# A change to a kernel

A Trainium2 kernel in Tile for eight cores. Each change is traced through the code before it is run; then its result is given, and at the end why.

## The inputs

From the reference program:

~~~python
kernel_name = 'mk_perceiver_d1_seqx_r4_9e3074'
~~~

The reference program's inputs, by name, type and shape, before any split over the cores:

~~~text
x: bfloat16 [4, 256, 256]
ctx_512: bfloat16 [4, 4096, 128]
L0_xattn_Wq: bfloat16 [256, 256]
L0_xattn_Wkv: bfloat16 [512, 128]
L0_xattn_Wo: bfloat16 [256, 256]
L0_attn_in_proj_w: bfloat16 [1024, 256]
L0_attn_conv_w: bfloat16 [512, 1, 4]
L0_attn_conv_b: bfloat16 [512]
L0_attn_x_proj_w: bfloat16 [48, 512]
L0_attn_dt_proj_w: bfloat16 [512, 16]
L0_attn_dt_proj_b: bfloat16 [512]
L0_attn_A_log: bfloat16 [512, 16]
L0_attn_D: bfloat16 [512]
L0_attn_out_proj_w: bfloat16 [256, 512]
L0_ffn_w_gate: bfloat16 [1024, 256]
L0_ffn_w_up: bfloat16 [1024, 256]
L0_ffn_w_down: bfloat16 [256, 1024]
~~~

## The kernel

This version passes the check below.

~~~python
from contextlib import ExitStack
import concourse.bass as bass
from concourse import mybir
from concourse.replica_groups import get_hbm_peer
AF = mybir.ActivationFunctionType
OP = mybir.AluOpType
AX = mybir.AxisListType
BF = mybir.dt.bfloat16
F32 = mybir.dt.float32
MAGIC = 12582912.0
EPS = 1e-5
PAIR = ("core_a", "core_b")
def input_shard_spec():
    return {
        "x": (PAIR, None, None),
        "ctx_512": (PAIR, None, None),
        "L0_xattn_Wq": ("hbm", None),
    }
def kernel(tc, ins, outs):
    with ExitStack() as es:
        _kernel(tc, ins, outs, es)
def _kernel(tc, ins, outs, es):
    nc = tc.nc
    V, S, G, PE = nc.vector, nc.scalar, nc.gpsimd, nc.tensor
    out = outs[0]
    CH = [128, 128]
    NCH = len(CH)
    OFF = [sum(CH[:c]) for c in range(NCH)]
    const = es.enter_context(tc.sbuf_pool(name="const", bufs=1))
    work = es.enter_context(tc.sbuf_pool(name="work", bufs=2))
    pacc = es.enter_context(tc.psum_pool(name="pacc", bufs=1))
    pm = es.enter_context(tc.psum_pool(name="pm", bufs=2))
    pw = es.enter_context(tc.psum_pool(name="pw", bufs=1))
    def ct(shape, dt, name):
        return const.tile(shape, dt, name=name)
    def ps(shape, dt=F32):
        return pm.tile(shape, dt, name="m", tag="m")
    def psw(shape, dt=F32):
        return pw.tile(shape, dt, name="w", tag="w")
    orecv = [ct([128, 2, CH[c]], BF, f"orecv{c}") for c in range(NCH)]
    precv = [ct([128, 256], BF, f"precv{c}") for c in range(NCH)]
    gath = [ct([CH[c] // 2, 8, 256], BF, f"gath{c}") for c in range(NCH)]
    fw = ct([128, 8, 768], BF, "fw")
    wgat = ct([128, 8, 4], F32, "wgat")
    cc = es.enter_context(
        tc.collective(
            replica_groups=[list(range(8))],
            shared_outs=[t[:] for t in orecv + precv + gath + [fw, wgat]],
            sems=3 * NCH + 2,
        )
    )
    x_sb = ct([128, 2, 256], BF, "x_sb")
    ctx_sb = ct([128, 32, 128], BF, "ctx_sb")
    wq_sb = ct([128, 256], BF, "wq_sb")
    wkv_sb = ct([128, 2, 128], BF, "wkv_sb")
    ctx_v = ins["ctx_512"][:, :, :].rearrange("b (p j) l -> p (b j) l", p=128)
    xv = ins["x"][:, :, :].rearrange("b (i p) d -> p (b i) d", p=128)
    nc.sync.dma_start(out=x_sb[:], in_=xv)
    nc.scalar.dma_start(out=ctx_sb[:, 0:4], in_=ctx_v[:, 0:4])
    nc.scalar.dma_start(out=wq_sb[:], in_=ins["L0_xattn_Wq"][:, :])
    spid = nc.sync.partition_id()
    hh = spid % 2
    ho = 1 - hh
    for w in range(2):
        nc.sync.dma_start(out=wkv_sb[:, w], in_=ins["L0_xattn_Wkv"][bass.ds(hh * 128 + 256 * w, 128), :])
    nc.sync.dma_start(out=ctx_sb[:, 4:12], in_=ctx_v[:, 4:12])
    nc.sync.dma_start(out=ctx_sb[:, 12:20], in_=ctx_v[:, 12:20])
    nc.sync.dma_start(out=ctx_sb[:, 20:32], in_=ctx_v[:, 20:32])
    S.preload_act_table_set("natural_log_exp_and_others")
    vpid = nc.vector.partition_id() % 2
    wo_sb = ct([128, 2, 2, 128], BF, "wo_sb")
    wip_sb = ct([128, 6, 256], BF, "wip_sb")
    cw_sb = ct([128, 4, 4], BF, "cw_sb")
    cbrow = ct([128, 512], BF, "cbrow")
    V.memset(cbrow[:], 0.0)
    xpw_sb = ct([48, 512], BF, "xpw_sb")
    dtw_sb = ct([128, 2, 16], BF, "dtw_sb")
    dtbrow = ct([128, 256], BF, "dtbrow")
    V.memset(dtbrow[:], 0.0)
    alog_sb = ct([128, 2, 16], BF, "alog_sb")
    dvec = ct([128, 2], BF, "dvec")
    wout_sb = ct([128, 2, 256], BF, "wout_sb")
    wsl = ct([128, 3, 256], BF, "wsl")
    wo = ins["L0_xattn_Wo"][:, :].rearrange("(k p) h -> p k h", p=128)
    ipw = ins["L0_attn_in_proj_w"]
    cw = ins["L0_attn_conv_w"]
    cb = ins["L0_attn_conv_b"]
    xpw = ins["L0_attn_x_proj_w"]
    for q, h in ((0, hh), (1, ho)):
        nc.sync.dma_start(
            out=wip_sb[:, 2 * q : 2 * q + 2, :],
            in_=ipw[bass.ds(h * 256, 256), :].rearrange("(k p) d -> p k d", p=128),
        )
        nc.sync.dma_start(
            out=cw_sb[:, 2 * q : 2 * q + 2, :],
            in_=cw[bass.ds(h * 256, 256), :, :].rearrange("(k p) o j -> p k (o j)", p=128),
        )
        nc.sync.dma_start(out=wo_sb[:, :, q, :], in_=wo[:, :, bass.ds(h * 128, 128)])
        nc.sync.dma_start(out=cbrow[0:1, q * 256 : q * 256 + 256], in_=cb[None, bass.ds(h * 256, 256)])
        nc.sync.dma_start(out=xpw_sb[:, q * 256 : q * 256 + 256], in_=xpw[:, bass.ds(h * 256, 256)])
    nc.sync.dma_start(
        out=wip_sb[:, 4:6, :], in_=ipw[bass.ds(hh * 256 + 512, 256), :].rearrange("(k p) d -> p k d", p=128)
    )
    nc.sync.dma_start(
        out=dtw_sb[:], in_=ins["L0_attn_dt_proj_w"][bass.ds(hh * 256, 256), :].rearrange("(k p) r -> p k r", p=128)
    )
    nc.sync.dma_start(out=dtbrow[0:1, :], in_=ins["L0_attn_dt_proj_b"][None, bass.ds(hh * 256, 256)])
    nc.sync.dma_start(
        out=alog_sb[:], in_=ins["L0_attn_A_log"][bass.ds(hh * 256, 256), :].rearrange("(k p) r -> p k r", p=128)
    )
    nc.sync.dma_start(
        out=dvec[:], in_=ins["L0_attn_D"][bass.ds(hh * 256, 256)].rearrange("(k p) -> p k", p=128)
    )
    nc.sync.dma_start(
        out=wout_sb[:],
        in_=ins["L0_attn_out_proj_w"][:, bass.ds(hh * 256, 256)].rearrange("(k p) e -> p k e", p=128),
    )
    fww = [ins["L0_ffn_w_gate"], ins["L0_ffn_w_up"], ins["L0_ffn_w_down"]]
    for i in range(2):
        nc.sync.dma_start(out=wsl[:, i], in_=fww[i][bass.ds(spid * 128, 128), :])
    nc.sync.dma_start(out=wsl[:, 2].rearrange("p (k i) -> p k i", k=2),
                      in_=fww[2][:, bass.ds(spid * 128, 128)].rearrange("(k p) i -> p k i", p=128))
    ident = ct([128, 128], BF, "ident")
    V.memset(ident[:], 0.0)
    G.affine_select(out=ident[:], in_=ident[:], compare_op=OP.not_equal, fill=1.0, base=0,
                    pattern=[[-1, 128]], channel_multiplier=1)
    m8 = ct([128, 8], F32, "m8")
    qmask = ct([128, 4], F32, "qmask")
    V.memset(m8[:], 1.0)
    G.affine_select(out=m8[:], in_=m8[:], compare_op=OP.is_ge, fill=0.0, base=0,
                    pattern=[[-16, 8]], channel_multiplier=1)
    G.affine_select(out=m8[:], in_=m8[:], compare_op=OP.is_ge, fill=0.0, base=15,
                    pattern=[[16, 8]], channel_multiplier=-1)
    vaug = ct([128, 32, 8, 32], BF, "vaug")
    lastG = None
    for j in range(0, 32, 4):
        lastG = G.memset(vaug[:, j : j + 4, :, 16:32], 1.0)
    def transpose_to(dst, srcs, copy_eng=None, pool=None):
        n = len(srcs)
        p = srcs[0].shape[0]
        f = srcs[0].shape[1]
        t = (pool or ps)([128, n, p], BF)
        for k, s in enumerate(srcs):
            PE.transpose(t[:f, k, :], s, ident[:p, :p])
        if copy_eng is S:
            S.copy(dst, t[:f])
        else:
            V.tensor_copy(dst, t[:f])
    st = ct([128, 2, 6], F32, "st")
    mv = ct([128, 2, 2], F32, "mv")
    lv = ct([128, 2], F32, "lv")
    rs = ct([128, 2], F32, "rs")
    xn0 = ct([128, 2, 256], BF, "xn0")
    xcent = ct([128, 2, 256], BF, "xcent")
    wqT = ct([128, 2, 128], BF, "wqT")
    wkvT = ct([128, 2, 128], BF, "wkvT")
    x0T = ct([128, 2, 256], BF, "x0T")
    qbd = [ct([128, 4, CH[c]], BF, f"qbd{c}") for c in range(NCH)]
    def norm_x(i):
        V.tensor_scalar(xn0[:, i], x_sb[:, i], mv[:, i, 0:1], rs[:, i : i + 1], OP.subtract, OP.mult)
    def ln_x(i, norm=True):
        V.bn_stats(out=st[:, i], in_=x_sb[:, i])
        V.bn_aggr(out=mv[:, i], in_=st[:, i])
        S.activation(lv[:, i : i + 1], mv[:, i, 1:2], AF.Ln, bias=EPS)
        S.activation(rs[:, i : i + 1], lv[:, i : i + 1], AF.Exp, scale=-0.5)
        if norm:
            norm_x(i)
    def q_tr(i):
        transpose_to(x0T[:, :, i * 128 : i * 128 + 128], [xn0[:, i, 0:128], xn0[:, i, 128:256]])
    def q_mm(i):
        qps = ps([128, 128])
        for k in range(2):
            PE.matmul(qps[:], lhsT=wqT[:, k], rhs=x0T[:, k, i * 128 : i * 128 + 128], start=(k == 0), stop=(k == 1))
        last = None
        for c in range(NCH):
            if OFF[c] // 128 != i:
                continue
            o = OFF[c] % 128
            for g in range(4):
                src, m = qps[:, o : o + CH[c]], qmask[:, g : g + 1]
                if g >= 2 and i == 0:
                    S.mul(qbd[c][:, g], src, m)
                else:
                    last = V.tensor_scalar(qbd[c][:, g], src, m, None, OP.mult)
        return last
    kT = ct([128, 32, 128], BF, "kT")
    cTs = {}
    def kv_tr(g, eng=None):
        cT = work.tile([128, 4, 128], BF, name="cT")
        transpose_to(cT[:], [ctx_sb[:, j] for j in range(4 * g, 4 * g + 4)], eng)
        cTs[g] = cT
    def k_mm(g, split=False):
        cT = cTs[g]
        kp = ps([128, 4, 128])
        PE.matmul(kp[:].rearrange("p a b -> p (a b)"), lhsT=wkvT[:, 0], rhs=cT[:].rearrange("p a b -> p (a b)"),
                  start=True, stop=True)
        if split:
            S.copy(kT[:, 4 * g : 4 * g + 2], kp[:, 0:2])
            V.tensor_copy(kT[:, 4 * g + 2 : 4 * g + 4], kp[:, 2:4])
        else:
            V.tensor_copy(kT[:, 4 * g : 4 * g + 4], kp[:])
    def v_mm(g):
        cT = cTs.pop(g)
        vp = ps([128, 4, 128])
        for j in range(4):
            PE.matmul(vp[:, j], lhsT=cT[:, j], rhs=wkvT[:, 1], start=True, stop=True)
        return V.tensor_copy(vaug[:, 4 * g : 4 * g + 4, :, 0:16], vp[:].rearrange("p j (h d) -> p j h d", d=16))
    def spin(dst, n, w=512, behind=None):
        for _ in range(n):
            m = PE.matmul(dst[:, 0:w], lhsT=warm[:, 0:128], rhs=warm[:, 0:w], start=True, stop=True)
            if behind is not None:
                queue_behind(m, behind)
    with tc.manual_schedule(engines={mybir.EngineType.PE, mybir.EngineType.Activation, mybir.EngineType.DVE}):
        warm = ct([128, 512], BF, "warm")
        V.memset(warm[:], 0.0)
        wps = ps([128, 512])
        spin(wps, 6)
        ln_x(0)
        kv_tr(0)
        transpose_to(wqT[:], [wq_sb[:, 0:128], wq_sb[:, 128:256]], S)
        V.tensor_tensor(qmask[:], m8[:, 0:4], m8[:, 4:8], OP.add)
        spin(wps, 1, 256)
        q_tr(0)
        transpose_to(wkvT[:], [wkv_sb[:, 0], wkv_sb[:, 1]], S)
        q_mm(0)
        spin(wps, 1, 256)
        k_mm(0, True)
        spin(wps, 1, 512)
    hooks = {}
    def queue_behind(ins, first):
        tc.add_manual_dep(ins.ins, first.ins.name,
                          mybir.DependencyInfo(mybir.DependencyClass.NoSync, mybir.DependencyReason.DATA))
    accs = [None] * NCH
    def attention(c, pS, with_kv):
        T = CH[c]
        nk = 128 // T
        ns = 32 // nk
        acc = pacc.tile([128, 2, T], F32, name="acc", tag="acc")
        accs[c] = acc
        ptile = {}
        def scores(i):
            s = pS.tile([128, 2, nk, 4 * T], F32, name="s", tag="s")
            for kk in range(nk):
                for rg in range(2):
                    r = slice(64 * rg, 64 * rg + 64)
                    PE.matmul(s[:, rg, kk], lhsT=kT[r, i * nk + kk], rhs=qbd[c][r].rearrange("p g t -> p (g t)"),
                              start=True, stop=True)
            p = work.tile([128, 2, nk, 4, T], BF, name="p", tag="p", bufs=4)
            e = S.activation(p[:].rearrange("p a k g t -> p a (k g t)"), s[:].rearrange("p a k f -> p a (k f)"),
                             AF.Exp, scale=0.25)
            if i == 3:
                hooks.setdefault("s", e)
            ptile[i] = p
        def pv(i):
            p = ptile.pop(i)
            for kk in range(nk):
                j = i * nk + kk
                for rg in range(2):
                    for g in range(4):
                        hooks["pv"] = PE.matmul(acc[32 * g : 32 * g + 32, rg], lhsT=vaug[:, j, 4 * rg + g], rhs=p[:, rg, kk, g],
                                  start=(j == 0 and rg == 0), stop=(j == 31), tile_position=(0, 32 * g),
                                  skip_group_check=True)
        for i in range(0, ns + 2, 2):
            if i:
                yield
            g = i // 4
            for d in range(2):
                if i + d < ns:
                    scores(i + d)
            if with_kv and i < ns:
                if i % 4 == 0:
                    if i == 0:
                        v_mm(0)
                    if g < 7:
                        kv_tr(g + 1)
                        k_mm(g + 1)
                elif g < 7:
                    hooks.setdefault("v", v_mm(g + 1))
            for d in range(2):
                if i >= 2:
                    pv(i - 2 + d)
        yield
    W = {}
    def prep_mamba():
        def tr(dst, srcs):
            transpose_to(dst, srcs, None, psw)
        anat = ct([128, 2, 16], F32, "anat")
        queue_behind(S.activation(anat[:], alog_sb[:], AF.Exp), hooks["s"])
        W["anat"] = anat
        ln_x(1)
        yield
        q_tr(1)
        q_mm(1)
        yield
        for i in range(2):
            G.tensor_scalar(xcent[:, i], x_sb[:, i], mv[:, i, 0:1], 1.0, OP.subtract, OP.mult)
        wop = ct([128, 2, 2, 8, 32], BF, "wop")
        V.memset(wop[:], 0.0)
        for k in range(2):
            V.tensor_copy(wop[:, k, :, :, 0:16], wo_sb[:, k].rearrange("p q (h d) -> p q h d", d=16))
        woT = ct([128, 4, 2, 128], BF, "woT")
        for k in range(2):
            tr(woT[:, :, k],
                         [wop[:, k, q, 4 * s : 4 * s + 4].rearrange("p h e -> p (h e)")
                          for q in range(2) for s in range(2)])
            yield
        woTc = ct([128, 4, 256], BF, "woTc")
        wsum = ct([128, 4], F32, "wsum")
        V.tensor_reduce(wsum[:], woT[:].rearrange("p s k d -> p s (k d)"), AX.X, OP.add)
        V.tensor_scalar(wsum[:], wsum[:], -1.0 / 256.0, None, OP.mult)
        for s in range(4):
            V.tensor_scalar(woTc[:, s], woT[:, s].rearrange("p k d -> p (k d)"), wsum[:, s : s + 1], None, OP.add)
        W["woT"], W["woTc"] = woT, woTc
        yield
        wcT = ct([128, 2, 4, 4, 128], BF, "wcT")
        wzT = ct([128, 2, 2, 128], BF, "wzT")
        cwf = ct([128, 4, 4], F32, "cwf")
        V.tensor_copy(cwf[:], cw_sb[:])
        for b in range(4):
            wt = work.tile([128, 4, 256], BF, name="wt")
            for j in range(4):
                V.tensor_scalar(wt[:, j], wip_sb[:, b], cwf[:, b, j : j + 1], None, OP.mult)
            for k in range(2):
                tr(wcT[:, k, b], [wt[:, j, k * 128 : k * 128 + 128] for j in range(4)])
                yield
        for b in range(2):
            tr(wzT[:, :, b], [wip_sb[:, 4 + b, k * 128 : k * 128 + 128] for k in range(2)])
        W["wcT"], W["wzT"] = wcT, wzT
        yield
        ones48 = ct([48, 128], BF, "ones48")
        G.memset(ones48[:], 1.0)
        selB = ct([48, 2, 8, 16], BF, "selB")
        for w in range(2):
            G.affine_select(out=selB[:, w], in_=ones48[:].rearrange("p (r n) -> p r n", n=16),
                            compare_op=OP.is_equal, fill=0.0, base=-16 - 16 * w,
                            pattern=[[0, 8], [-1, 16]], channel_multiplier=1)
        dtwT = ct([16, 2, 128], BF, "dtwT")
        tr(dtwT[:], [dtw_sb[:, b] for b in range(2)])
        wbc = ct([128, 4, 2, 128], BF, "wbc")
        wdt = ct([128, 4, 256], BF, "wdt")
        for k in range(4):
            pb = psw([128, 2, 256])
            PE.matmul(pb[:, 0], lhsT=xpw_sb[:, k * 128 : k * 128 + 128],
                      rhs=selB[:].rearrange("p w r n -> p (w r n)"), start=True, stop=True)
            PE.matmul(pb[:, 1], lhsT=xpw_sb[0:16, k * 128 : k * 128 + 128],
                      rhs=dtwT[:].rearrange("p b e -> p (b e)"), start=True, stop=True)
            V.tensor_copy(wbc[:, k].rearrange("p w c -> p (w c)"), pb[:, 0])
            V.tensor_copy(wdt[:, k], pb[:, 1])
            if k % 2:
                yield
        W["wbc"], W["wdt"] = wbc, wdt
        onesr = work.tile([128, 2048], BF, name="raw", tag="raw", bufs=2)
        G.memset(onesr[:], 1.0)
        sel1 = ct([128, 16, 8, 16], BF, "sel1")
        G.affine_select(out=sel1[:], in_=onesr[:].rearrange("p (g e n) -> p g e n", g=16, e=8),
                        compare_op=OP.is_equal, fill=0.0, base=0,
                        pattern=[[-8, 16], [-1, 8], [0, 16]], channel_multiplier=1)
        selT = ct([128, 16, 128], BF, "selT")
        G.affine_select(out=selT[:], in_=onesr[:].rearrange("p (g e) -> p g e", g=16),
                        compare_op=OP.is_ge, fill=0.0, base=0,
                        pattern=[[128, 16], [-16, 128]], channel_multiplier=1)
        G.affine_select(out=selT[:], in_=selT[:], compare_op=OP.is_ge, fill=0.0, base=15,
                        pattern=[[-128, 16], [16, 128]], channel_multiplier=-1)
        anat = W["anat"]
        aneg = ct([128, 2, 16], BF, "aneg")
        V.tensor_scalar(aneg[:], anat[:], -1.0, None, OP.mult)
        selA = ct([128, 2, 16, 8, 16], BF, "selA")
        for b in range(2):
            G.tensor_tensor(selA[:, b].rearrange("p g e n -> p (g e) n"),
                            sel1[:].rearrange("p g e n -> p (g e) n"),
                            aneg[:, b : b + 1, :].to_broadcast([128, 128, 16]), OP.mult)
        W["sel1"], W["selT"], W["selA"] = sel1, selT, selA
        yield
        dvf = ct([128, 2], F32, "dvf")
        V.tensor_copy(dvf[:], dvec[:])
        diagD = ct([128, 2, 128], BF, "diagD")
        for b in range(2):
            V.tensor_scalar(diagD[:, b], ident[:], dvf[:, b : b + 1], None, OP.mult)
        W["diagD"] = diagD
        woutT = ct([128, 2, 256], BF, "woutT")
        for k in range(2):
            tr(woutT[:, :, k * 128 : k * 128 + 128],
                         [wout_sb[:, k, b * 128 : b * 128 + 128] for b in range(2)])
        W["woutT"] = woutT
        o128 = ct([128, 128], BF, "o128")
        G.memset(o128[:], 1.0 / 256.0)
        W["o128"] = o128
        onesrow = ct([128, 128], BF, "onesrow")
        G.memset(onesrow[:], 1.0)
        W["onesrow"] = onesrow
        xnT = ct([128, 2, 4 + 256], BF, "xnT")
        G.memset(xnT[:, :, 0:4], 0.0)
        W["xnT"] = xnT
        hst = ct([128, 32], BF, "hst")
        G.memset(hst[:], 0.0)
        W["hst"] = hst
    def prep_ffn0():
        wsum = ct([128, 4], F32, "wsumf")
        G.memset(wsum[:], 0.0)
        for i in range(3):
            V.tensor_reduce(wsum[:, i : i + 1], wsl[:, i], AX.X, OP.add, apply_absolute_value=True)
        sem = cc.sems[3 * NCH + 1]
        inc = cc.remote_dma_broadcast_einops(wgat[:], wsum[:], remote_sem=sem, repeat="R p f -> S p R f")
        cc.wait_inc(sem, inc, acquire=[wgat[:]])
    def prep_ffn():
        onesf = ct([128, 128], F32, "onesf")
        G.memset(onesf[:], 1.0)
        mp = ps([128, 8, 4])
        PE.matmul(mp[:].rearrange("p r i -> p (r i)"), lhsT=onesf[:], rhs=wgat[:].rearrange("p r i -> p (r i)"),
                  start=True, stop=True)
        ms = ct([128, 4], F32, "ms")
        V.tensor_reduce(ms[:], mp[:].rearrange("p r i -> p i r"), AX.X, OP.add)
        yield
        wm = ct([128, 3], F32, "wm")
        V.tensor_scalar(wm[:], ms[:, 0:3], 1.0 / 262144.0, EPS, OP.mult, OP.max)
        wr = ct([128, 3], F32, "wr")
        V.reciprocal(wr[:], wm[:])
        tp = ct([128, 2, 3, 256], BF, "tp")
        for i in range(3):
            V.tensor_scalar(tp[:, 0, i], wsl[:, i], wr[:, i : i + 1], 0.5, OP.mult, OP.is_gt)
            V.tensor_scalar(tp[:, 1, i], wsl[:, i], wr[:, i : i + 1], -0.5, OP.mult, OP.is_lt)
        V.tensor_tensor(tp[:, 0], tp[:, 0], tp[:, 1], OP.subtract)
        yield
        fsend = ct([128, 768], BF, "fsend")
        transpose_to(fsend[:].rearrange("p (a b) -> p a b", b=128),
                     [tp[:, 0, i, k * 128 : k * 128 + 128] for i in range(3) for k in range(2)])
        inc = cc.remote_dma_broadcast_einops(fw[:], fsend[:], remote_sem=cc.sems[3 * NCH], repeat="R p f -> S p R f")
        cc.wait_inc(cc.sems[3 * NCH], inc, acquire=[fw[:]])
        cst = ct([128, 2], F32, "cst")
        V.tensor_tensor(cst[:, 0:1], wm[:, 0:1], wm[:, 0:1], OP.mult)
        V.tensor_scalar(cst[:, 0:1], cst[:, 0:1], wm[:, 1:2], 1.0 / 127.0**3, OP.mult, OP.mult)
        V.tensor_scalar(cst[:, 1:2], wm[:, 2:3], 1.0 / 127.0, None, OP.mult)
        W["cst"] = cst
    def pair_send(dst, src, sem):
        for arm in tc.SwitchCoreId([mybir.EngineType.Pool], n=128):
            pr = get_hbm_peer(arm.pa)
            cc.remote_dma(dst, src, remote_sem=sem, dma_engine_mask=pr.peer_dma_mask,
                          pid=pr.peer_pid, routing_id=pr.peer_routing_id)
        cc.wait_inc(sem, 16, acquire=[dst])
    def voff(c, nm):
        TO = CH[c] // 2
        return nc.vector.snap(vpid * TO if nm == "own" else (1 - vpid) * TO)
    offs = {(c, nm): voff(c, nm) for c in range(NCH) for nm in ("own", "peer")}
    oowns = {}
    def front(c, nxt=None):
        T = CH[c]
        acc = accs[c]
        den = work.tile([128, 2, T], F32, name="den", bufs=1)
        V.stream_shuffle(den[:].rearrange("p a t -> p (a t)"), acc[:].rearrange("p a t -> p (a t)"),
                         mask=[16 + (i % 16) for i in range(32)])
        S.activation(den[:], den[:], AF.Ln)
        S.activation(den[:], den[:], AF.Exp, scale=-1.0)
        oown = const.tile([128, 2, T], BF, name=f"oown{c}")
        V.tensor_tensor(oown[:], acc[:], den[:], OP.mult)
        spin(ps([128, 512]), 5, 512, hooks["pv"])
        if nxt is not None:
            next(nxt)
        pair_send(orecv[c][:], oown[:], cc.sems[3 * c])
        oowns[c] = oown
    def mid(c, extra=None):
        last = c == NCH - 1
        def pz(shape, dt=F32):
            return extra.tile(shape, dt, name="t", tag="t") if extra is not None else ps(shape, dt)
        T = CH[c]
        TO = T // 2
        nsp = 128 // TO
        t0 = OFF[c]
        ti, off = t0 // 128, t0 % 128
        oown = oowns[c]
        osets = [oown[:, 0], oown[:, 1], orecv[c][:, 0], orecv[c][:, 1]]
        x1 = ps([128, 2, T])
        for s in range(-1, 4):
            for k in range(2):
                if s < 0:
                    PE.matmul(x1[:, k], lhsT=xcent[:, ti, k * 128 : k * 128 + 128], rhs=ident[:, off : off + T],
                              start=(k == 0), stop=False, skip_group_check=True)
                else:
                    PE.matmul(x1[:, k], lhsT=W["woTc"][:, s, k * 128 : k * 128 + 128], rhs=osets[s],
                              start=False, stop=(s == 3), skip_group_check=True)
        yield
        sq = work.tile([128, 2, T], BF, name="sq")
        S.activation(sq[:], x1[:], AF.Square)
        vp = ps([128, T])
        for k in range(2):
            PE.matmul(vp[:], lhsT=W["o128"][:], rhs=sq[:, k], start=(k == 0), stop=(k == 1))
        rstd = work.tile([128, T], F32, name="rstd")
        S.activation(rstd[:], vp[:], AF.Ln, bias=EPS)
        S.activation(rstd[:], rstd[:], AF.Exp, scale=-0.5)
        xnT = W["xnT"]
        V.tensor_tensor(xnT[:, :, 4 + t0 : 4 + t0 + T], x1[:],
                        rstd[:, None, :].to_broadcast([128, 2, T]), OP.mult)
        yield
        def silu(src, n, nm):
            xc = work.tile([128, n, T], BF, name=f"xc{nm}")
            V.tensor_scalar(xc[:], src, -40.0, None, OP.max)
            e = work.tile([128, n, T], F32, name=f"e{nm}", bufs=1)
            S.activation(e[:], src if False else xc[:], AF.Exp, scale=-1.0)
            S.activation(e[:], e[:], AF.Ln, bias=1.0)
            sg = work.tile([128, n, T], BF, name=f"sg{nm}")
            S.activation(sg[:], e[:], AF.Exp, scale=-1.0)
            o = work.tile([128, n, T], BF, name=f"sl{nm}")
            V.tensor_tensor(o[:], xc[:], sg[:], OP.mult)
            return o
        xp = ps([128, 4, T])
        for b in range(4):
            for j in range(4):
                for k in range(2):
                    a = 4 + t0 - 3 + j
                    PE.matmul(xp[:, b], lhsT=W["wcT"][:, k, b, j], rhs=xnT[:, k, a : a + T],
                              start=(j == 0 and k == 0), stop=False, skip_group_check=True)
            PE.matmul(xp[:, b], lhsT=cbrow[:, b * 128 : b * 128 + 128], rhs=W["onesrow"][:, 0:T],
                      start=False, stop=True, skip_group_check=True)
            yield
        xa = silu(xp[:], 4, "x")
        yield
        zp = ps([128, 2, T])
        for b in range(2):
            for k in range(2):
                PE.matmul(zp[:, b], lhsT=W["wzT"][:, k, b], rhs=xnT[:, k, 4 + t0 : 4 + t0 + T],
                          start=(k == 0), stop=(k == 1))
        dp = ps([128, 2, T])
        for b in range(2):
            for k in range(4):
                PE.matmul(dp[:, b], lhsT=W["wdt"][:, k, b * 128 : b * 128 + 128], rhs=xa[:, k],
                          start=(k == 0), stop=False, skip_group_check=True)
            PE.matmul(dp[:, b], lhsT=dtbrow[:, b * 128 : b * 128 + 128], rhs=W["onesrow"][:, 0:T],
                      start=False, stop=True, skip_group_check=True)
        bcp = ps([128, 2, T])
        for w in range(2):
            for k in range(4):
                PE.matmul(bcp[:, w], lhsT=W["wbc"][:, k, w], rhs=xa[:, k], start=(k == 0), stop=(k == 3))
        yield
        de = work.tile([128, 2, T], F32, name="de")
        V.tensor_scalar(de[:], dp[:], 30.0, None, OP.min)
        S.activation(de[:], de[:], AF.Exp)
        S.activation(de[:], de[:], AF.Ln, bias=1.0)
        delta = work.tile([128, 2, T], BF, name="delta")
        V.tensor_tensor(delta[:], dp[:], de[:], OP.max)
        bc = work.tile([128, 2, T], BF, name="bc")
        V.tensor_copy(bc[:], bcp[:])
        dx = work.tile([128, 2, T], BF, name="dx")
        V.tensor_tensor(dx[:], delta[:], xa[:, 0:2], OP.mult)
        yield
        zs = silu(zp[:], 2, "z")
        yield
        y = psw([128, 2, T])
        NG = 512 // T
        first = True
        for b in range(2):
            PE.matmul(y[:, b], lhsT=W["diagD"][:, b], rhs=xa[:, b], start=(b == 0), stop=False,
                      skip_group_check=True)
        for b in range(2):
            for g0 in range(0, 16, NG):
                zz = pz([128, NG, T])
                for g in range(NG):
                    PE.matmul(zz[:, g], lhsT=W["selA"][:, b, g0 + g].rearrange("p e n -> p (e n)"),
                              rhs=delta[:, b], start=True, stop=True)
                dA = work.tile([128, NG, T + 2], BF, name="dA", bufs=3)
                G.memset(dA[:, :, 0:2], 0.0)
                S.activation(dA[:, :, 2:], zz[:], AF.Exp)
                bx = ps([128, NG, T])
                for g in range(NG):
                    PE.matmul(bx[:, g], lhsT=W["sel1"][:, g0 + g].rearrange("p e n -> p (e n)"),
                              rhs=dx[:, b], start=True, stop=True)
                dB = work.tile([128, NG, T + 2], BF, name="dB", bufs=3)
                G.memset(dB[:, :, 0:1], 0.0)
                hs = W["hst"][:, b * 16 + g0 : b * 16 + g0 + NG]
                G.tensor_copy(dB[:, :, 1], hs)
                if last:
                    bxs = work.tile([128, NG, T], BF, name="bxs", bufs=2)
                    S.copy(bxs[:], bx[:])
                    bx = bxs
                V.tensor_tensor(dB[:, :, 2:], bx[:], bc[:, 0:1, :].to_broadcast([128, NG, T]), OP.mult)
                h = work.tile([128, NG, T + 2], BF, name="h", bufs=3)
                V.tensor_tensor_scan(h[:].rearrange("p g t -> p (g t)"), dA[:].rearrange("p g t -> p (g t)"),
                                     dB[:].rearrange("p g t -> p (g t)"), 0.0, OP.mult, OP.add)
                if c + 1 < NCH:
                    G.tensor_copy(hs, h[:, :, T + 1])
                hc = work.tile([128, NG, T], BF, name="hc", bufs=3)
                eng = G if last and (g0 + NG < 16 or b == 0) else V
                eng.tensor_tensor(hc[:], h[:, :, 2:], bc[:, 1:2, :].to_broadcast([128, NG, T]), OP.mult)
                for g in range(NG):
                    PE.matmul(y[:, b], lhsT=W["selT"][:, g0 + g], rhs=hc[:, g],
                              start=False, stop=(g0 + g == 15), skip_group_check=True)
                yield
        y2 = {}
        for nm in ("peer", "own"):
            t = work.tile([128, 2, nsp, TO], BF, name=f"y2{nm}", bufs=1)
            for r in range(nsp):
                V.tensor_tensor(t[:, :, r], y[:, :, bass.ds(offs[c, nm], TO)], zs[:, :, bass.ds(offs[c, nm], TO)], OP.mult)
            y2[nm] = t
        y2s[c] = y2
    y2s = {}
    def out_proj(c):
        T = CH[c]
        TO = T // 2
        nsp = 128 // TO
        t0 = OFF[c]
        ti, off = t0 // 128, t0 % 128
        oown = oowns[c]
        y2 = y2s[c]
        odup = work.tile([128, 4, nsp, TO], BF, name="odup")
        selx = work.tile([128, nsp, TO], BF, name="selx")
        for r in range(nsp):
            V.tensor_copy(odup[:, 0:2, r], oown[:, :, bass.ds(offs[c, "own"], TO)])
            V.tensor_copy(odup[:, 2:4, r], orecv[c][:, :, bass.ds(offs[c, "own"], TO)])
            sx = V.tensor_copy(selx[:, r], ident[:, bass.ds(offs[c, "own"] + off, TO)])
            queue_behind(sx, hooks["v"])
        pp = ps([128, 256])
        for b in range(2):
            PE.matmul(pp[:], lhsT=y2["peer"][:, b].rearrange("p r t -> p (r t)"), rhs=W["woutT"][:, b],
                      start=(b == 0), stop=(b == 1))
        psend = const.tile([128, 256], BF, name=f"psend{c}")
        V.tensor_copy(psend[:], pp[:])
        pair_send(precv[c][:], psend[:], cc.sems[3 * c + 1])
        x2p = ps([128, 256])
        PE.matmul(x2p[:], lhsT=selx[:].rearrange("p r t -> p (r t)"), rhs=x_sb[:, ti], start=True, stop=False)
        for s in range(4):
            PE.matmul(x2p[:], lhsT=odup[:, s].rearrange("p r t -> p (r t)"),
                      rhs=W["woT"][:, s].rearrange("p k d -> p (k d)"), start=False, stop=False)
        for b in range(2):
            PE.matmul(x2p[:], lhsT=y2["own"][:, b].rearrange("p r t -> p (r t)"), rhs=W["woutT"][:, b],
                      start=False, stop=(b == 1))
        x2 = const.tile([128, 256], F32, name=f"x2{c}")
        V.tensor_tensor(x2[:], x2p[:], precv[c][:], OP.add)
        x2s[c] = x2
    x2s = {}
    def ffn(c, pf):
        def ps(shape, dt=F32):
            return pf.tile(shape, dt, name="f", tag="f")
        T = CH[c]
        TO = T // 2
        nsp = 128 // TO
        HW = 1024 // nsp
        t0 = OFF[c]
        x2 = x2s[c]
        sm = work.tile([128, 24], F32, name="sm")
        mean, var = sm[:, 6:7], sm[:, 7:8]
        V.bn_stats(out=sm[:, 0:6], in_=x2[:])
        V.bn_aggr(out=sm[:, 6:8], in_=sm[:, 0:6])
        xc = work.tile([128, 256], F32, name="fxc")
        V.tensor_scalar(xc[:], x2[:], mean, None, OP.subtract)
        amax = sm[:, 8:9]
        V.tensor_reduce(amax, xc[:], AX.X, OP.max, apply_absolute_value=True)
        lnv, rstd, sd = sm[:, 9:10], sm[:, 10:11], sm[:, 11:12]
        S.activation(lnv, var, AF.Ln, bias=EPS)
        S.activation(sd, lnv, AF.Exp, scale=0.5)
        S.activation(rstd, lnv, AF.Exp, scale=-0.5)
        flo, f = sm[:, 12:13], sm[:, 13:14]
        V.tensor_scalar(flo, sd, EPS, amax, OP.mult, OP.max)
        V.reciprocal(f, flo)
        V.tensor_scalar(f, f, 127.0, None, OP.mult)
        qf = work.tile([128, 256], F32, name="qf")
        V.tensor_scalar(qf[:], xc[:], f, MAGIC, OP.mult, OP.add)
        q = work.tile([128, 256], BF, name="q")
        V.tensor_scalar(q[:], qf[:], -MAGIC, None, OP.add)
        ax, cf, ci = sm[:, 14:15], sm[:, 15:16], sm[:, 16:17]
        V.tensor_tensor(ax, rstd, flo, OP.mult)
        V.tensor_scalar(cf, ax, ax, W["cst"][:, 0:1], OP.mult, OP.mult)
        V.tensor_tensor(cf, cf, ax, OP.mult)
        V.reciprocal(ci, cf)
        V.tensor_scalar(ci, ci, EPS, None, OP.mult)
        yield
        qT = work.tile([128, 2, TO], BF, name="qT")
        qtp = ps([128, 2, 128], BF)
        for k in range(2):
            PE.transpose(qtp[:, k], q[:, k * 128 : k * 128 + 128], ident[:])
        V.tensor_copy(qT[:], qtp[:, :, 0:TO])
        gp, up = ps([128, HW]), ps([128, HW])
        for w, dst in ((0, gp), (1, up)):
            for k in range(2):
                for h in range(nsp):
                    PE.matmul(dst[TO * h : TO * h + TO].rearrange("p (a b) -> p a b", b=128), lhsT=qT[:, k],
                              rhs=fw[:, h * (HW // 128) : (h + 1) * (HW // 128), w * 256 + k * 128 : w * 256 + k * 128 + 128],
                              start=(k == 0), stop=(k == 1), tile_position=(0, TO * h), skip_group_check=True)
        yield
        r2 = work.tile([128, HW], F32, name="r2", bufs=1)
        S.activation(r2[:], gp[:], AF.Relu)
        S.activation(r2[:], r2[:], AF.Square)
        H = work.tile([128, HW], F32, name="H", bufs=1)
        V.tensor_tensor(H[:], r2[:], up[:], OP.mult)
        ah, sw = sm[:, 17:18], sm[:, 18:19]
        V.tensor_reduce(ah, H[:], AX.X, OP.max, apply_absolute_value=True)
        step = 64
        while step >= TO:
            for q0 in range(0, 128, 2 * step):
                V.tensor_copy(sw[q0 : q0 + step], ah[q0 + step : q0 + 2 * step])
                V.tensor_copy(sw[q0 + step : q0 + 2 * step], ah[q0 : q0 + step])
            V.tensor_tensor(ah, ah, sw, OP.max)
            step //= 2
        yield
        f2, s2 = sm[:, 19:20], sm[:, 20:21]
        V.tensor_tensor(f2, ah, ci, OP.max)
        V.reciprocal(f2, f2)
        V.tensor_scalar(f2, f2, 127.0, None, OP.mult)
        V.tensor_scalar(H[:], H[:], f2, MAGIC, OP.mult, OP.add)
        q2 = work.tile([128, HW], BF, name="q2")
        V.tensor_scalar(q2[:], H[:], -MAGIC, None, OP.add)
        V.tensor_scalar(s2, ah, cf, EPS, OP.mult, OP.max)
        V.tensor_scalar(s2, s2, W["cst"][:, 1:2], None, OP.mult)
        q2T = work.tile([128, HW // 128, 128], BF, name="q2T")
        transpose_to(q2T[:], pool=ps, srcs=[q2[:, j * 128 : j * 128 + 128] for j in range(HW // 128)])
        dn = ps([TO, 256])
        yield
        nj = HW // 128
        for h in range(nsp):
            for j in range(nj):
                PE.matmul(dn[:], lhsT=q2T[:, j, TO * h : TO * h + TO], rhs=fw[:, h * nj + j, 512:768],
                          start=(h == 0 and j == 0), stop=(h == nsp - 1 and j == nj - 1))
        fin = const.tile([TO, 256], BF, name=f"fin{c}")
        V.scalar_tensor_tensor(fin[:], dn[:], s2[0:TO], x2[0:TO], OP.mult, OP.add)
        inc = cc.remote_dma_broadcast_einops(gath[c][:], fin[:], remote_sem=cc.sems[3 * c + 2],
                                             repeat="R p f -> S p R f")
        cc.wait_inc(cc.sems[3 * c + 2], inc, acquire=[gath[c][:]])
        for h in range(2):
            eng = nc.scalar if (h and c == NCH - 1) else nc.sync
            eng.dma_start(
                out=out[:, t0 + h * TO : t0 + h * TO + TO, :].rearrange("b p d -> p b d"),
                in_=gath[c][:].rearrange("p (b h) d -> p h b d", h=2)[:, h],
            )
    def run(*gens, rounds=1000):
        gens = [list(g) for g in gens]
        while gens and rounds:
            rounds -= 1
            for e in list(gens):
                for _ in range(e[1]):
                    try:
                        next(e[0])
                    except StopIteration:
                        gens.remove(e)
                        break
    with tc.psum_pool(name="pS", bufs=2) as pS:
        a0 = attention(0, pS, True)
        next(a0)
        next(a0)
        with tc.issue_after(hooks["v"].ins):
            run((a0, 1), (prep_mamba(), 1))
            prep_ffn0()
        a1 = attention(1, pS, False)
        front(0, a1)
        m0 = mid(0)
        run((m0, 2), (a1, 1), rounds=5)
        run((m0, 1), (a1, 1), (prep_ffn(), 1))
        front(1)
    with tc.psum_pool(name="pt", bufs=2) as pt, tc.psum_pool(name="pf", bufs=2) as pf:
        m1 = mid(1, pt)
        run((m1, 1), rounds=5)
        out_proj(0)
        run((m1, 2), (ffn(0, pf), 1))
        out_proj(1)
        run((ffn(1, pf), 1))
~~~

## The check

Each version is built for the chip and then run in the instruction-level simulator with its race detector on. The run must end, and the outputs must be finite and agree with the reference within bounds. A version can fail by a data race, a semaphore race, a deadlock, NaN or inf, wrong values, a read of memory that it has not written, or a refusal by the build. The simulator fills memory that was never written with NaN and refuses most reads of bytes that still belong to an earlier tile. Tile gives a tile its slot at its first write; tiles of one tag take their slots in the order in which the code first writes them, while other ready work may be reordered; a deadlock over slots is found when the kernel is built. The race detector takes semaphore waits and drains, with what follows from them, as order. Queue order serves between TensorE's matmuls and transposes, except in the row-tile case below; on another engine it does not order a compute instruction's write after an earlier compute instruction's read, whatever the distance. It also counts as data races, when nothing orders them, two engines on one PSUM bank and 32-partition quadrant, reads included; two matmuls from different row tiles of one tiling mode into one bank and quadrant; and two Pool instructions in which different Q7 cores both read or both write the same 16 partitions, the cores being counted from each operand's start partition. A wait on an engine's compute instruction covers its earlier compute instructions. Most reads of SBUF or PSUM bytes last written under another tensor's name are refused, padding included.

## Change 1, to the kernel above

~~~diff
--- before.py
+++ after.py
@@ -131,6 +131,7 @@
                     pattern=[[-16, 8]], channel_multiplier=1)
     G.affine_select(out=m8[:], in_=m8[:], compare_op=OP.is_ge, fill=0.0, base=15,
                     pattern=[[16, 8]], channel_multiplier=-1)
+    blk1 = ct([128, 8], BF, "blk1")
     vaug = ct([128, 32, 8, 32], BF, "vaug")
     lastG = None
     for j in range(0, 32, 4):
@@ -184,6 +185,7 @@
                     last = V.tensor_scalar(qbd[c][:, g], src, m, None, OP.mult)
         return last
     kT = ct([128, 32, 128], BF, "kT")
+    kmx = ct([128, 512], BF, "kmx")
     cTs = {}
     def kv_tr(g, eng=None):
         cT = work.tile([128, 4, 128], BF, name="cT")
@@ -199,6 +201,14 @@
             V.tensor_copy(kT[:, 4 * g + 2 : 4 * g + 4], kp[:, 2:4])
         else:
             V.tensor_copy(kT[:, 4 * g : 4 * g + 4], kp[:])
+    def k_sq(g):
+        k = kT[:, 4 * g : 4 * g + 4].rearrange("p a b -> p (a b)")
+        if g == 0:
+            G.tensor_tensor(kmx[:], k, k, OP.mult)
+            return
+        t = work.tile([128, 512], BF, name="ksq")
+        G.tensor_tensor(t[:], k, k, OP.mult)
+        G.tensor_tensor(kmx[:], kmx[:], t[:], OP.max)
     def v_mm(g):
         cT = cTs.pop(g)
         vp = ps([128, 4, 128])
@@ -271,15 +281,78 @@
                 if i % 4 == 0:
                     if i == 0:
                         v_mm(0)
+                        k_sq(0)
                     if g < 7:
                         kv_tr(g + 1)
                         k_mm(g + 1)
+                        k_sq(g + 1)
                 elif g < 7:
                     hooks.setdefault("v", v_mm(g + 1))
             for d in range(2):
                 if i >= 2:
                     pv(i - 2 + d)
         yield
+    LIMIT = 0.0
+    def score_flag():
+        G.tensor_copy(blk1[:], m8[:])
+        qs = []
+        for c in range(NCH):
+            t = ct([128, 512], BF, f"qsq{c}")
+            q = qbd[c][:].rearrange("p g t -> p (g t)")
+            G.tensor_tensor(t[:], q, q, OP.mult)
+            qs.append(t)
+        for t in qs[1:]:
+            G.tensor_tensor(qs[0][:], qs[0][:], t[:], OP.max)
+        mx = ct([8, 3], F32, "mx")
+        for i, t in enumerate((qs[0], kmx)):
+            p = ps([8, 512])
+            PE.matmul(p[:], lhsT=blk1[:], rhs=t[:], start=True, stop=True)
+            V.tensor_reduce(mx[:, i : i + 1], p[:], AX.X, OP.max)
+        prod = ct([8, 1], BF, "prod")
+        V.tensor_tensor(prod[:], mx[:, 0:1], mx[:, 1:2], OP.mult)
+        p = ps([1, 8])
+        PE.matmul(p[:], lhsT=prod[:], rhs=ident[0:8, 0:8], start=True, stop=True)
+        top = ct([1, 1], F32, "top")
+        V.tensor_reduce(top[:], p[:], AX.X, OP.max)
+        flag = ct([1, 1], mybir.dt.int32, "flag")
+        V.tensor_scalar(flag[:], top[:], LIMIT, None, OP.is_gt)
+        return nc.values_load(
+            flag[0:1, 0:1],
+            engines=[mybir.EngineType.PE, mybir.EngineType.Activation, mybir.EngineType.DVE],
+            min_val=0, max_val=1)
+    def safe_attention(c):
+        T = CH[c]
+        acc = accs[c]
+        ones = work.tile([128, 128], BF, name="gone", bufs=1)
+        V.memset(ones[:], 1.0)
+        rmax = work.tile([128, 8, 8], F32, name="rmax", bufs=1)
+        for rg in range(2):
+            r = slice(64 * rg, 64 * rg + 64)
+            for g in range(4):
+                for b in range(8):
+                    s = ps([T, 512])
+                    PE.matmul(s[:], lhsT=qbd[c][r, g], rhs=kT[r, 4 * b : 4 * b + 4].rearrange("p a b -> p (a b)"),
+                              start=True, stop=True)
+                    V.tensor_reduce(rmax[0:T, 4 * rg + g, b : b + 1], s[:], AX.X, OP.max)
+        mneg = work.tile([128, 8], F32, name="mneg", bufs=1)
+        V.tensor_reduce(mneg[0:T], rmax[0:T], AX.X, OP.max)
+        V.tensor_scalar(mneg[0:T], mneg[0:T], -1.0, None, OP.mult)
+        dm = work.tile([128, 8, T], BF, name="dm", bufs=1)
+        for h in range(8):
+            V.tensor_scalar(dm[0:T, h], ident[0:T, 0:T], mneg[0:T, h : h + 1], None, OP.mult)
+        for j in range(32):
+            for rg in range(2):
+                r = slice(64 * rg, 64 * rg + 64)
+                s = ps([128, 4 * T])
+                PE.matmul(s[:], lhsT=ones[0:T], rhs=dm[0:T, 4 * rg : 4 * rg + 4].rearrange("p h t -> p (h t)"),
+                          start=True, stop=False)
+                PE.matmul(s[:], lhsT=kT[r, j], rhs=qbd[c][r].rearrange("p g t -> p (g t)"), start=False, stop=True)
+                e = work.tile([128, 4, T], BF, name="sp")
+                S.activation(e[:].rearrange("p g t -> p (g t)"), s[:], AF.Exp, scale=0.25)
+                for g in range(4):
+                    PE.matmul(acc[32 * g : 32 * g + 32, rg], lhsT=vaug[:, j, 4 * rg + g], rhs=e[:, g],
+                              start=(j == 0 and rg == 0), stop=(j == 31), tile_position=(0, 32 * g),
+                              skip_group_check=True)
     W = {}
     def prep_mamba():
         def tr(dst, srcs):
@@ -445,13 +518,15 @@
     def front(c, nxt=None):
         T = CH[c]
         acc = accs[c]
+        with tc.If(flags[0] != 0):
+            safe_attention(c)
         den = work.tile([128, 2, T], F32, name="den", bufs=1)
         V.stream_shuffle(den[:].rearrange("p a t -> p (a t)"), acc[:].rearrange("p a t -> p (a t)"),
                          mask=[16 + (i % 16) for i in range(32)])
-        S.activation(den[:], den[:], AF.Ln)
+        S.activation(den[:], den[:], AF.Ln, scale=2.0**-12)
         S.activation(den[:], den[:], AF.Exp, scale=-1.0)
         oown = const.tile([128, 2, T], BF, name=f"oown{c}")
-        V.tensor_tensor(oown[:], acc[:], den[:], OP.mult)
+        V.scalar_tensor_tensor(oown[:], acc[:], 2.0**-12, den[:], OP.mult, OP.mult)
         spin(ps([128, 512]), 5, 512, hooks["pv"])
         if nxt is not None:
             next(nxt)
@@ -736,6 +811,7 @@
         with tc.issue_after(hooks["v"].ins):
             run((a0, 1), (prep_mamba(), 1))
             prep_ffn0()
+        flags = [score_flag()]
         a1 = attention(1, pS, False)
         front(0, a1)
         m0 = mid(0)
~~~

### Trace

1. The hunks, in order.
   - `blk1`: const tile [128,8] BF.
   - `kmx`: const tile [128,512] BF, 1 KiB.
   - `k_sq`: Pool squares of `kT` groups, work tag `ksq` (two slots, 1 KiB each).
   - `attention`: calls `k_sq(0)` and `k_sq(g + 1)`.
   - `score_flag`: Pool squares of both `qbd`, three PSUM tiles of tag `m`, `mx`, `prod`, `top`, `flag`, and `values_load` on PE, Activation and DVE.
   - `safe_attention`: tags `gone`, `rmax`, `mneg`, `dm`, `sp`; PSUM tag `m`; rewrites `acc`.
   - `front`: `tc.If`, Ln scale 2^-12, and a `scalar_tensor_tensor` for `oown`.
   - Driver: `flags = [score_flag()]` before `a1`.

2. `blk1`, `kmx` and `k_sq`. `G.tensor_copy(blk1[:], m8[:])` writes the whole tile from `m8`, which the `affine_select` pair made 1 exactly on partitions 16h to 16h+15. `k_sq(0)` writes all of `kmx`. The calls with g+1 run for i = 0, 4, ..., 24 with g = 0..6, so groups 1 to 7 each write `t` and then take the max. At i = 28, g = 7 and nothing is called. Does each `k_sq` read a written `kT`? Group 0 comes from the manual block's `k_mm(0, True)` and the others from the `k_mm(g + 1)` on the line before. All Pool operands are SBUF and start at partition 0, so each Q7 core keeps its own 16 partitions. Closed.

3. `score_flag` inputs. `qbd[0]` comes from `q_mm(0)`. `qbd[1]` comes from `q_mm(1)` in `prep_mamba`, which `run((a0, 1), (prep_mamba(), 1))` drains before the call. Column g of `qbd` is nonzero in blocks g and g+4 (`qmask` is `m8[:, 0:4]` plus `m8[:, 4:8]`), so the `blk1` product gives squared norms per head. Each `p` of the loop is [8,512] fp32, exactly 2 KiB. `mx` columns 0 and 1 are written and column 2 is never read. `prod` [8,1] against `ident[0:8, 0:8]`, both BF, gives [1,8], reduced into `top`.

4. The flag. `V.tensor_scalar(flag[:], top[:], LIMIT, None, OP.is_gt)` with LIMIT = 0.0 yields 1 whenever any norm product is positive. With random fp32-drawn inputs that is always, so the safe branch runs in both fronts. `flag` is int32 in SBUF, written before `values_load`, and Tile supplies the wait. The engines in the branch are PE (matmuls), Activation (`S.activation`) and DVE (`V.`), which match the three listed. No Pool or DMA instruction is inside.

5. Scores of the safe path. For rg = 0, g = 0, b = 0: lhsT `qbd[0][0:64, 0]` is [64,128] and rhs `kT[0:64, 0:4]` is [64,512], so out is [128,512] with query on the partition. `rmax[0:T, 4 * rg + g, b : b + 1]` takes the max. The last trip is rg = 1, g = 3, b = 7, writing column 7 of head 7. All 64 entries are written before the reduce into `mneg`.
   Could two row tiles meet in one bank? Tag `m` has two slots. The tile of rg = 1, b = 0 takes the slot of rg = 0, g = 3, b = 6, and its first write waits for that tile's `tensor_reduce`, which waited for its matmul. Ordered by semaphores.

6. The shifted scores. `dm[0:T, h]` is the identity times the negated max of head h. `ones` transposed times `dm` puts -max(t,h) in every key row, in the order g, t for heads 4rg to 4rg+3. The second matmul adds kT·q in the same layout.
   Does bf16 rounding of the max spoil the result? The same rounded shift enters numerator and denominator, so it cancels.
   Is the pair in one bank a row-tile race? The first has K = 128 and the second K = 64 at rows 0 or 64. They are not row tiles of one tiling mode, and the 128-row matmul occupies the second's rows as well. The check's race clause names one tiling mode. PE order then serves, and the Trainium skill's PSUM page says that matmuls start and complete in program order. `start=True` then `start=False` over the same 512 columns accumulates. Closed for both rg.

7. The slots of `s` in that loop alternate: j = 0 rg = 0 slot X, rg = 1 slot Y, j = 1 rg = 0 slot X. Each reuse waits on the `Exp` that read the slot. `e` has two slots, reused only after the eight-matmul pair's four reads of it. At j = 31 the pattern is unchanged.

8. Rewriting `acc`. `start=(j == 0 and rg == 0)` occurs once per g. Each clears the 2 KiB bank on quadrant g (as the skill's PSUM page describes the zero region), overwriting the fast path's sums in rg = 0. The later rg = 1, j = 0 matmul finds clear bits and overwrites. Afterwards all accumulate up to `stop=(j == 31)`. Both halves are 512 bytes in one bank, and K = 128 throughout, so the only tiles are column tiles at distinct quadrants. The fast path's `pv` matmuls precede on the same engine. The shuffle on DVE waits for the last writes. `vaug` is fully written by then: the `v_mm` calls and the Pool memsets.

9. Is `acc` of the right chunk alive? `front(0, a1)` calls `next(nxt)` after the `oown` line, so `acc` for chunk 1 is first written after chunk 0's readers. `front(1)` runs after `a1` is exhausted. Closed.

10. Normalisation. The row sum lies roughly between 1 and 4096, so the Ln argument lies between 2^-12 and 1. Exp with scale -1 gives 4096/den, and acc times 2^-12 times that is acc/den. `scalar_tensor_tensor` has one PSUM input (`acc`) and one SBUF input (`den`), both starting at partition 0, so the one-PSUM-input rule holds. The result equals the previous softmax.

11. Slot deadlock around `tc.If`. The branch is a discrete unit needing tag `m`. At front(0) the last `m` tiles are the three of `score_flag`, whose readers all precede the flag. At front(1) the last `m` tiles belong to `mid(0)` and `prep_ffn`, both drained by `run`, with every reader traced before the `If`. None needs anything coded after it. The tiles with one buffer, `gone`, `rmax`, `mneg` and `dm`, are released by readers inside the first branch. How the builder places an `If` among older unissued readers is not printed, and that remains a residual doubt.

12. Space. PSUM: `acc` 1 bank, `m` 2, `w` 1, `s` two slots of two banks. That makes 8, with no new tag added. SBUF grows by about 3 KiB const (`kmx`, two `qsq`) and about 6.5 KiB work (`ksq` 2, `dm` 2, `sp` 2, small ones). Const comes to about 121 KiB and work to about 63 KiB before, so the new total stays near 194 KiB, well below 208.

13. Neighbours. `hooks["pv"]` is still set only by the fast path, so `spin` after the `If` orders behind an earlier PE instruction. Exp and Ln share the preloaded set. `pair_send`, its semaphores and its waits are untouched.

14. Weighing. No certain fault was found. The riskiest new accesses are the K = 128 and K = 64 matmuls into one bank of tag `m`, closed by their differing tiling modes and PE order, and the rewritten `acc`, closed by `start=(j == 0 and rg == 0)`. Builder treatment of the conditional is the remaining doubt. The forecast is that the version passes.

Verdict before the run: it passes the check (chance of passing: 73 in 100).

### Result

The version was refused by the build.

~~~text
AssertionError: tensor_tensor on nc.gpsimd: max with in0 dt.bfloat16, in1 dt.bfloat16 and out dt.bfloat16 has no Pool-engine datapath: with a floating-point out the Pool engine runs only pow, or add, subtract and mult on floating-point inputs (neuron-cc: NCC_IBIR766 "the Pool engine only supports pow/add/subtract/mult for float TensorTensor", or NCC_IXCG966 / NCC_IXCG083 when in0 is a 32- or 64-bit integer); use nc.vector.tensor_tensor
~~~

## Trying a fix

The message refuses a `tensor_tensor` on `nc.gpsimd` with op max and bf16 inputs and output: with a floating-point output Pool runs only pow, add, subtract and mult. Step 2 checked the partitions of `k_sq` but not its operator. Change 1 set the fault off with `G.tensor_tensor(kmx[:], kmx[:], t[:], OP.max)`, where `kmx` and `t` are both BF. The calls with groups 1 to 7 reach it. `score_flag` has the same slip in `G.tensor_tensor(qs[0][:], qs[0][:], t[:], OP.max)`, reached once for two chunks. The Pool squares use mult and are allowed. A repair has to keep the running maximum, since a sum would loosen the bound behind the flag. Vector runs max on these SBUF operands, as the message proposes, so both max lines move there and the squares stay on Pool.

~~~diff
--- before.py
+++ after.py
@@ -209,5 +209,5 @@
         t = work.tile([128, 512], BF, name="ksq")
         G.tensor_tensor(t[:], k, k, OP.mult)
-        G.tensor_tensor(kmx[:], kmx[:], t[:], OP.max)
+        V.tensor_tensor(kmx[:], kmx[:], t[:], OP.max)
     def v_mm(g):
         cT = cTs.pop(g)
@@ -303,5 +303,5 @@
             qs.append(t)
         for t in qs[1:]:
-            G.tensor_tensor(qs[0][:], qs[0][:], t[:], OP.max)
+            V.tensor_tensor(qs[0][:], qs[0][:], t[:], OP.max)
         mx = ct([8, 3], F32, "mx")
         for i, t in enumerate((qs[0], kmx)):
~~~

No floating-point max is left on Pool. Eight Vector instructions replace eight on Pool; their operands all start at partition 0, and Tile adds the waits between the Pool squares and the Vector maxima, also for the two `ksq` slots. No tile or space is added. The build stopped early, so the `tc.If`, the loaded flag and the rewritten `acc` are still untested and may hide a second fault. That is the main risk; passing is still the likelier outcome. Chance of passing: 66 in 100.

The patched version passed the check.

The run confirms that the build accepts both maxima on `V`, and that the `tc.If`, the loaded flag and the rewritten `acc` pass too; it was not run on a chip. The patch cures the fault. It keeps the whole change except Pool as the engine of the eight maxima, which now take a place in Vector's queue. Neither hunk was tested alone, but the same rule covers both lines.

## Why change 1 failed

The build's message gives the deciding rule: an elementwise operation needs a datapath on the engine that the code names, and Pool's floating-point `tensor_tensor` has none for max. Before the change nothing asked for one: the kernel's `selA` product and the `hc` product that may go through `eng` both use `OP.mult`. The squares that the change adds on Pool use it as well, so they could stay there.

On a chip. The build refuses this version, so no program exists and nothing reaches a chip.

The trace in hindsight. Step 2 went wrong. It said that groups 1 to 7 "each write `t` and then take the max" and closed on "All Pool operands are SBUF and start at partition 0". That tested memory and core placement, and assumed without checking that Pool has a floating-point max. Step 3 passed over the second max, on the `qsq` tiles, without naming its op or engine. The check of an operation against its engine belonged in both steps. Step 12's "work about 63 KiB before" is also too low: the work tags times their buffers come to about 73 KiB, so the new total is near 205 KiB and not 194. That is still below 208, so space was not the cause, but little of it is left.

Step 14's remaining doubt, the treatment of the conditional, was not the cause: the patched version keeps the same `tc.If`. Its forecast that the version passes was wrong, and its list of risks named neither Pool max.

To carry over. When a change adds a Pool `tensor_tensor` with a floating-point out, check the ALU op as well as the memory and partitions: by the build's message only pow, or add, subtract and mult on floating-point inputs, are accepted, so a bfloat16 max belongs on `nc.vector`.
